# A change to a kernel

A Trainium2 kernel in raw Bass. Each change is traced through the code before it is run; then its result is given, and at the end why.

## The inputs

The reference program's inputs, by name, type and shape:

~~~text
x: float32 [512, 512]
src: int32 [16384]
dst: int32 [16384]
edge_type_4: int32 [16384]
edge_weight: float32 [16384]
L0_gnn_W: float32 [512, 512]
L0_gnn_b: float32 [512]
L0_gnn_diffusion_weights: float32 [4]
L1_gnn_W_self: float32 [512, 512]
L1_gnn_b_self: float32 [512]
L1_gnn_W_rel: float32 [4, 512, 512]
L1_gnn_b_rel: float32 [4, 512]
L1_gnn_ln1_g: float32 [512]
L1_gnn_ln1_b: float32 [512]
L1_gnn_ln2_g: float32 [512]
L1_gnn_ln2_b: float32 [512]
L1_gnn_W_ffn1: float32 [512, 1024]
L1_gnn_b_ffn1: float32 [1024]
L1_gnn_W_ffn2: float32 [1024, 512]
L1_gnn_b_ffn2: float32 [512]
L2_gnn_weight: float32 [512, 512]
L2_gnn_bias: float32 [512]
L3_gnn_Wl1: float32 [512, 512]
L3_gnn_bl1: float32 [512]
L3_gnn_Wr1: float32 [512, 512]
L3_gnn_Wl2: float32 [512, 512]
L3_gnn_bl2: float32 [512]
L3_gnn_Wr2: float32 [512, 512]
~~~

## The kernel

This version passes the check below. Parts that the changes do not touch are left out, as marked.

~~~python
from contextlib import ExitStack
import concourse.bass as bass
from concourse import mybir
F32 = mybir.dt.float32
F32R = mybir.dt.float32r
BF16 = mybir.dt.bfloat16
F16 = mybir.dt.float16
I32 = mybir.dt.int32
ALU = mybir.AluOpType
ACT = mybir.ActivationFunctionType
AX = mybir.AxisListType
PE, DVE = mybir.EngineType.PE, mybir.EngineType.DVE
P = 128
N = 512
D = 512
E = 16384
R = 4
NT = N // P
KT = D // P
CH = E // P
V = 3
WD = P // (V * R + 1)
NW = -(-N // WD)
WC = 4
WK = R * WD
WM = V * WK + WD
OUT_R = R + 1
GROUP = 4
UNROLL = 2 * GROUP
RING = UNROLL
LAST = NW - 1
LEAD = CH // 8
PACE = (CH - LEAD) // LAST
F1 = 2 * D
GT = F1 // P
EPS = 1e-5
HOPS = 3
assert N == D and WM <= P and LAST % UNROLL == 0 and LEAD + PACE * LAST == CH and E % P == 0
def gnn_program(nc, x_in, src_in, dst_in, typ_in, wgt_in, w0_in, b0_in, dw_in, wself_in, bself_in, wrel_in, brel_in,
                g1_in, be1_in, g2_in, be2_in, wf1_in, bf1_in, wf2_in, bf2_in, w2_in, b2_in,
                wl1_in, bl1_in, wr1_in, wl2_in, bl2_in, wr2_in, out):
    with ExitStack() as keep:
        def sem(name):
            return keep.enter_context(nc.semaphore(name))
        def sb(name, shape, dt):
            return keep.enter_context(nc.sbuf_tensor(name, shape, dt))
        wall = sb("wall", [P, OUT_R, NT, N], F32)
        x = sb("x", [P, NT, D], F32)
        ident = sb("ident", [P, P], F32)
        ones = sb("ones", [P, P], F32)
        psum = [keep.enter_context(nc.psum_tensor(f"bank{i}", [P, 512], F32)) for i in range(8)]
        eye = sb("eye", [P, 2 * N - P], F32)
        eps = sb("eps", [P, 1], F32)
        slow_flag = sb("slow_flag", [P, 1], I32)
        def load_flag(engine, kind):
            return engine.to_reg(nc.values_load_multi_w_load_instructions(
                slow_flag[0:1, 0:1], [kind], min_val=0, max_val=1,
                skip_runtime_bounds_check_because="the chip writes 0 or 1")[1][0])
# ... lines 59 to 63 left out
def build_matrices(nc, sem, wall, x, ident, ones, eye, eps, slow_flag, load_flag, psum, x_in, src_in, dst_in, typ_in,
                   wgt_in, w0_in, b0_in):
    with ExitStack() as ctx:
        def sb(name, shape, dt):
            return ctx.enter_context(nc.sbuf_tensor(name, shape, dt))
        src_hot = sb("src_hot", [P, CH, N], BF16)
        win = sb("win", [P, RING, WC, WM], BF16)
        key_hot = sb("key_hot", [P, RING, WC, WK], BF16)
        z_sb = sb("z_sb", [P, GROUP, N], F32)
        key_iota = sb("key_iota", [P, R, N], F16)
        key_t = sb("key_t", [P, CH], F32)
        src_t = sb("src_t", [P, CH], F32)
        dst_t = sb("dst_t", [P, CH], F32)
        parts = sb("parts", [P, CH, V], F32)
        win_lo = sb("win_lo", [P, NW], F32)
        next_dst_i = sb("next_dst_i", [P, 1], I32)
        next_dst = sb("next_dst", [P, 1], F32)
        viol = sb("viol", [P, 4], F32)
        first_chunk = sb("first_chunk", [P, NW], I32)
        b0 = sb("b0", [P, D], F32)
        whole = wall[:].rearrange("p r t n -> p (r t n)")
        room = [whole[:, i * OUT_R * N:(i + 1) * OUT_R * N] for i in range(NT)]
        key_iota_i = room[0][:, 0:R * N].bitcast(I32)
        h_t = z_sb
        w0 = room[2][:, 0:KT * D].rearrange("p (k n) -> p k n", k=KT)
        h = room[3][:, 0:NT * D].rearrange("p (t n) -> p t n", t=NT)
        taken = [0]
        def small(*shape):
            size = 1
            for n in shape:
                size *= n
            ap = room[1][:, taken[0]:taken[0] + size]
            taken[0] += size
            return ap.rearrange("p (a b) -> p a b", a=shape[0]) if len(shape) == 2 else ap
        e_int = small(3, P).bitcast(I32)
        e_wgt = small(P)
        e_f32 = small(3, P)
        wgt_t = small(CH)
        rest = small(2, CH)
        part_b = small(V, CH // 2).bitcast(BF16)
        chunk_cmp = small(2, NW)
        disorder = small(P)
        span = small(3, NW)
        stats = small(NT, 6)
        mean_var = small(NT, 2)
        std, rstd, shift = small(NT), small(NT), small(NT)
        slow_src, slow_key, zeros = src_hot[:, 0, :], src_hot[:, 1:2 + V, :], src_hot[:, 2 + V, :]
        dst_loaded, src_loaded, typ_loaded, wgt_loaded = (sem(f"{n}_loaded") for n in ("dst", "src", "typ", "wgt"))
        x_loaded = [sem(f"x{t}_loaded") for t in range(NT)]
        w0_loaded, b0_loaded = sem("w0_loaded"), sem("b0_loaded")
        next_set, next_loaded = sem("next_set"), sem("next_loaded")
        const_set, const_ready = sem("const_set"), sem("const_ready")
        iota_ready, eye_set = sem("iota_ready"), sem("eye_set")
        edges_ready, edges_t_ready = sem("edges_ready"), sem("edges_t_ready")
        cmp_ready, cmp_sum_ready, plan_ready = sem("cmp_ready"), sem("cmp_sum_ready"), sem("plan_ready")
        chain_sem = sem("build_chain")
        var_ready, std_ready, shift_ready, h_ready = sem("var0_ready"), sem("std0_ready"), sem("shift0_ready"), sem("h0_ready")
        t_ready, t_out, proj_ready, proj_out = sem("h0_t_ready"), sem("h0_t_out"), sem("proj_ready"), sem("proj_out")
        proj_biased, counts_t_ready = sem("proj_biased"), sem("counts_t_ready")
        hot_ready, key_hot_ready, dst_hot_ready, win_ready = (
            sem("hot_ready"), sem("key_hot_ready"), sem("dst_hot_ready"), sem("win_ready"))
        z_ready, z_copied, z_t_ready, summed, counted = (
            sem("z_ready"), sem("z_copied"), sem("z_t_ready"), sem("summed"), sem("counted"))
        slow_free, slow_ready, slow_sum, slow_out = sem("slow_free"), sem("slow_ready"), sem("slow_sum"), sem("slow_out")
        slow_cnt, slow_cnt_out, slow_zero = sem("slow_cnt"), sem("slow_cnt_out"), sem("slow_zero")
        z_bank = proj_bank = psum[0:4]
        z_t_bank = psum[4:8]
        t_bank, edge_bank, cmp_bank = psum[4:6], psum[6], psum[7]
        chunked = "(c e) -> c e"
        def load_starts(kind, w, n):
            return nc.values_load_multi_w_load_instructions(
                first_chunk[0:1, bass.ds(w, n)], [kind], min_val=0, max_val=CH - WC,
                skip_runtime_bounds_check_because="clamped to that on the chip")[1]
        def columns(w):
            return slice(N - WD, N) if w is LAST else bass.ds(w * WD, WD)
        block = ctx.enter_context(nc.Block())
        @block.sync
        def _(sp):
            sp.dma_start(e_int[:, 0, :], dst_in.rearrange(chunked, e=P)).then_inc(dst_loaded, 16)
            for t in range(NT):
                sp.dma_start(x[:, t, :], x_in[t * P:(t + 1) * P, :]).then_inc(x_loaded[t], 16)
            sp.dma_start(w0, w0_in.rearrange("(k p) n -> p k n", p=P)).then_inc(w0_loaded, 16)
        @block.gpsimd
        def _(pool):
            pool.memset(next_dst_i[:], N).then_inc(next_set, 1)
            pool.memset(ident[:], 0.0).then_inc(const_set, 1)
            pool.memset(ones[:], 1.0).then_inc(const_ready, 1)
            pool.memset(eps[:], EPS).then_inc(const_ready, 1)
            pool.iota(win_lo[:], pattern=[[WD, NW]], base=0, channel_multiplier=0,
                      allow_small_or_imprecise_dtypes=True).then_inc(const_set, 1)
            pool.wait_ge(const_set, 2)
            pool.memset(win_lo[:, LAST:NW], float(N - WD)).then_inc(const_ready, 1)
            pool.affine_select(out=ident[:], in_=ident[:], compare_op=ALU.not_equal, fill=1.0, base=0,
                               pattern=[[-1, P]], channel_multiplier=1).then_inc(const_ready, 1)
            pool.iota(key_iota_i, pattern=[[1, R * N]], base=0, channel_multiplier=0).then_inc(iota_ready, 1)
            pool.wait_ge(iota_ready, 1)
            pool.tensor_copy(key_iota[:].rearrange("p r n -> p (r n)"), key_iota_i).then_inc(iota_ready, 1)
            pool.dma_start(b0[:], b0_in.partition_broadcast(P)).then_inc(b0_loaded, 16)
            pool.memset(eye[:], 0.0).then_inc(eye_set, 1)
            pool.wait_ge(eye_set, 1)
            pool.affine_select(out=eye[:], in_=eye[:], compare_op=ALU.not_equal, fill=1.0, base=N - P,
                               pattern=[[-1, 2 * N - P]], channel_multiplier=1).then_inc(eye_set, 1)
            pool.wait_ge(plan_ready, 2)
            slow = load_flag(pool, mybir.EngineType.Pool)
            def weigh(w, n):
                starts = load_starts(mybir.EngineType.Pool, w, n)
                for j in range(n):
                    pool.wait_ge(key_hot_ready, w + j + 1)
                    pool.wait_ge(dst_hot_ready, w + j + 1)
                    hot = key_hot[:, j, :, :].unsqueeze(2).broadcast_to([P, WC, V, WK])
                    wgt = parts[:, bass.ds(starts[j], WC), :].unsqueeze(3).broadcast_to([P, WC, V, WK])
                    pool.tensor_tensor(win[:, j, :, 0:V * WK].rearrange("p c (v k) -> p c v k", v=V), hot, wgt, ALU.mult)\
                        .then_inc(win_ready, 1)
            with pool.If_eq(slow, 0):
                weigh(0, UNROLL)
                with pool.Fori(1, LAST // UNROLL) as i:
                    weigh(i * UNROLL, UNROLL)
                weigh(LAST, 1)
            pool.wait_ge(b0_loaded, 16)
            for m in range(NT):
                pool.wait_ge(proj_out, m + 1)
                pool.tensor_tensor(x[:, m, :], x[:, m, :], b0[:], ALU.add).then_inc(proj_biased, 1)
        @block.scalar
        def _(act):
            act.dma_start(e_int[:, 1, :], src_in.rearrange(chunked, e=P)).then_inc(src_loaded, 16)
            act.dma_start(e_int[:, 2, :], typ_in.rearrange(chunked, e=P)).then_inc(typ_loaded, 16)
            act.wait_ge(next_set, 1)
            act.dma_start(next_dst_i[0:CH - 1, :], dst_in.rearrange(chunked, e=P)[1:CH, 0:1],
                          allow_slow_non_contiguous=True).then_inc(next_loaded, 16)
            act.dma_start(e_wgt, wgt_in.rearrange(chunked, e=P)).then_inc(wgt_loaded, 16)
            act.wait_ge(const_ready, 4)
            def empty(t):
                act.wait_ge(t_ready, t + 1)
                act.activation(h_t[:, :, t * P:(t + 1) * P], t_bank[t % 2][:].rearrange("p (k n) -> p k n", k=KT),
                               ACT.Copy).then_inc(t_out, 1)
            for t in range(NT):
                act.wait_ge(var_ready, t + 1)
                act.activation(std[:, t:t + 1], mean_var[:, t, 1:2], ACT.Sqrt, bias=eps[:]).then_inc(std_ready, 1)
                act.wait_ge(shift_ready, t + 1)
                act.activation(h[:, t, :], x[:, t, :], ACT.Relu, bias=shift[:, t:t + 1], scale=rstd[:, t:t + 1])\
                    .then_inc(h_ready, 1)
                if t > 0:
                    empty(t - 1)
            empty(NT - 1)
            for m in range(NT):
                act.wait_ge(proj_ready, m + 1)
                act.activation(x[:, m, :], proj_bank[m][:], ACT.Copy).then_inc(proj_out, 1)
            act.wait_ge(plan_ready, 2)
            slow = load_flag(act, mybir.EngineType.Activation)
            def copy_sums(first, w, k):
                act.wait_ge(z_ready, w + 1)
                if not first:
                    act.wait_ge(z_t_ready, w - GROUP + 1)
                act.activation(z_sb[0:WM, k, :], z_bank[k][0:WM, :], ACT.Copy).then_inc(z_copied, 1)
            def copy_counts(w, k):
                act.wait_ge(summed, w + 1)
                got = z_t_bank[k][:, NT * V * WK:NT * WM].rearrange("p (t d) -> p t d", t=NT)
                act.activation(wall[:, R, :, columns(w)], got, ACT.Copy).then_inc(counted, 1)
            def pass_of_windows(first, i):
                for side in range(2):
                    w0 = i * UNROLL + side * GROUP
                    if not first:
                        for k in range(GROUP):
                            copy_counts(w0 - 2 * GROUP + k, k)
                    for k in range(GROUP):
                        copy_sums(first and side == 0, w0 + k, k)
            with act.If_eq(slow, 0):
                pass_of_windows(True, 0)
                with act.Fori(1, LAST // UNROLL) as i:
                    pass_of_windows(False, i)
                for k in range(GROUP):
                    copy_counts(LAST - 2 * GROUP + k, k)
                copy_sums(False, LAST, 0)
                for k in range(GROUP):
                    copy_counts(LAST - GROUP + k, k)
                act.wait_ge(counted, LAST)
                copy_counts(LAST, 0)
        @block.vector
        def _(dve):
            links = [0]
            def link(ins):
                links[0] += 1
                ins.then_inc(chain_sem, 1)
                dve.wait_ge(chain_sem, links[0])
            dve.wait_ge(dst_loaded, 16)
            dve.tensor_copy(e_f32[:, 0, :], e_int[:, 0, :]).then_inc(edges_ready, 1)
            dve.wait_ge(src_loaded, 16)
            dve.tensor_copy(e_f32[:, 1, :], e_int[:, 1, :]).then_inc(edges_ready, 1)
            dve.wait_ge(typ_loaded, 16)
            dve.scalar_tensor_tensor(e_f32[:, 2, :], e_int[:, 2, :], float(N), e_int[:, 0, :], ALU.mult, ALU.add)\
                .then_inc(edges_ready, 1)
            dve.wait_ge(edges_ready, 1)
            dve.wait_ge(const_ready, 3)
            dve.tensor_scalar(chunk_cmp[:, 0, :], win_lo[:], e_f32[:, 0, P - 1:P], None, ALU.is_gt).then_inc(cmp_ready, 1)
            link(dve.tensor_scalar(span[:, 0, :], win_lo[:], float(WD), None, ALU.add))
            dve.tensor_scalar(chunk_cmp[:, 1, :], span[:, 0, :], e_f32[:, 0, 0:1], None, ALU.is_gt).then_inc(cmp_ready, 1)
            dve.wait_ge(next_loaded, 16)
            link(dve.tensor_copy(next_dst[:], next_dst_i[:]))
            dve.tensor_tensor(viol[:, 1:2], e_f32[:, 0, P - 1:P], next_dst[:], ALU.is_gt).then_inc(cmp_ready, 1)
            link(dve.tensor_tensor(disorder[:, 0:P - 1], e_f32[:, 0, 0:P - 1], e_f32[:, 0, 1:P], ALU.is_gt))
            dve.tensor_reduce(viol[:, 0:1], disorder[:, 0:P - 1], AX.X, ALU.add).then_inc(cmp_ready, 1)
            def scale_and_shift(t):
                dve.wait_ge(std_ready, t + 1)
                link(dve.reciprocal(rstd[:, t:t + 1], std[:, t:t + 1]))
                dve.tensor_scalar(shift[:, t:t + 1], mean_var[:, t, 0:1], rstd[:, t:t + 1], -1.0, ALU.mult, ALU.mult)\
                    .then_inc(shift_ready, 1)
            for t in range(NT):
                dve.wait_ge(x_loaded[t], 16)
                link(dve.bn_stats(stats[:, t, :], x[:, t, :]))
                dve.bn_aggr(mean_var[:, t, :], stats[:, t, :]).then_inc(var_ready, 1)
                if t > 0:
                    scale_and_shift(t - 1)
            scale_and_shift(NT - 1)
            dve.wait_ge(edges_t_ready, 4)
            dve.tensor_copy(src_t[:], edge_bank[:, 0:P]).then_inc(edges_ready, 1)
            dve.tensor_copy(key_t[:], edge_bank[:, P:2 * P]).then_inc(edges_ready, 1)
            dve.tensor_copy(dst_t[:], edge_bank[:, 3 * P:4 * P]).then_inc(edges_ready, 1)
            link(dve.tensor_copy(wgt_t, edge_bank[:, 2 * P:3 * P]))
            link(dve.tensor_copy(part_b[:, 0, :], wgt_t))
            link(dve.tensor_tensor(rest[:, 0, :], wgt_t, part_b[:, 0, :], ALU.subtract))
            link(dve.tensor_copy(part_b[:, 1, :], rest[:, 0, :]))
            link(dve.tensor_tensor(rest[:, 1, :], rest[:, 0, :], part_b[:, 1, :], ALU.subtract))
            link(dve.tensor_copy(part_b[:, 2, :], rest[:, 1, :]))
            link(dve.tensor_copy(parts[:].rearrange("p c v -> p v c"), part_b))
            dve.wait_ge(cmp_sum_ready, 1)
            link(dve.tensor_scalar(span[:, 0, :], cmp_bank[:, 0:NW], float(CH - WC), None, ALU.min))
            dve.tensor_copy(first_chunk[:], span[:, 0, :]).then_inc(plan_ready, 1)
            link(dve.scalar_tensor_tensor(span[:, 2, :], win_lo[:], -float(PACE) / WD, span[:, 0, :], ALU.mult, ALU.add))
            link(dve.tensor_tensor(span[:, 1, :], cmp_bank[:, NW:2 * NW], span[:, 0, :], ALU.subtract))
            link(dve.scalar_tensor_tensor(span[:, 2, :], span[:, 2, :], float(LEAD + PACE - 2 * WC), span[:, 1, :],
                                          ALU.subtract, ALU.max))
            link(dve.tensor_scalar(span[:, 2, :], span[:, 2, :], float(WC), None, ALU.is_gt))
            link(dve.tensor_reduce(viol[:, 2:3], span[:, 2, :], AX.X, ALU.add))
            link(dve.tensor_copy(viol[:, 3:4], cmp_bank[:, 2 * NW:2 * NW + 1]))
            link(dve.tensor_tensor(span[:, 1, 0:1], viol[:, 2:3], viol[:, 3:4], ALU.add))
            dve.tensor_scalar(slow_flag[:], span[:, 1, 0:1], 0.0, None, ALU.is_gt).then_inc(plan_ready, 1)
            dve.wait_ge(plan_ready, 2)
            slow = load_flag(dve, DVE)
            dve.wait_ge(iota_ready, 2)
            dve.wait_ge(edges_ready, 6)
            def source_hot(n):
                dve.tensor_scalar(src_hot[:, bass.ds(n, 1), :].squeeze(1), key_iota[:, 0, :], src_t[:, bass.ds(n, 1)], None,
                                  ALU.is_equal).then_inc(hot_ready, 1)
            def window(first, w, place, start):
                if w is not LAST:
                    for c in range(PACE):
                        source_hot(w * PACE + LEAD + c)
                if not first:
                    dve.wait_ge(z_ready, w - RING + 1)
                here = bass.ds(start, WC)
                key = key_t[:, here].unsqueeze(2).unsqueeze(3).broadcast_to([P, WC, R, WD])
                want = key_iota[:, :, columns(w)].unsqueeze(1).broadcast_to([P, WC, R, WD])
                dve.tensor_tensor(key_hot[:, place, :, :].rearrange("p c (r d) -> p c r d", r=R), key, want, ALU.is_equal)\
                    .then_inc(key_hot_ready, 1)
                dst = dst_t[:, here].unsqueeze(2).broadcast_to([P, WC, WD])
                want = key_iota[:, 0, columns(w)].unsqueeze(1).broadcast_to([P, WC, WD])
                dve.tensor_tensor(win[:, place, :, V * WK:WM], dst, want, ALU.is_equal).then_inc(dst_hot_ready, 1)
            def sum_parts(w, k):
                dve.wait_ge(z_t_ready, w + 1)
                got = z_t_bank[k][:, 0:NT * V * WK].rearrange("p (v r d) -> p r d v", v=V, d=WD)
                dve.tensor_reduce(wall[:, 0:R, :, columns(w)].rearrange("p r t d -> p (r t) d"),
                                  got, AX.X, ALU.add).then_inc(summed, 1)
            def pass_of_windows(first, sums, i):
                starts = load_starts(DVE, i * UNROLL, UNROLL)
                for side in range(2):
                    if side >= sums:
                        for k in range(GROUP):
                            sum_parts(i * UNROLL + (side - 3) * GROUP + k, k)
                    for j in range(side * GROUP, (side + 1) * GROUP):
                        window(first, i * UNROLL + j, j, starts[j])
            with dve.If_eq(slow, 0):
                for c in range(LEAD):
                    source_hot(c)
                pass_of_windows(True, 2, 0)
                pass_of_windows(False, 1, 1)
                with dve.Fori(2, LAST // UNROLL) as i:
                    pass_of_windows(False, 0, i)
                start, = load_starts(DVE, LAST, 1)
                for k in range(GROUP):
                    sum_parts(LAST - 3 * GROUP + k, k)
                window(False, LAST, 0, start)
# ... lines 345 to 348 left out
            with dve.If_ne(slow, 0):
                dve.memset(zeros, 0.0).then_inc(slow_zero, 1)
                dve.memset(slow_src, 0.0).then_inc(slow_free, 1)
                with dve.Fori(0, R) as r:
                    with dve.Fori(0, CH) as c:
# ... lines 354 to 356 left out
                        for v in range(V):
                            dve.tensor_scalar(slow_key[:, v, :], key_iota[:, bass.ds(r, 1), :].squeeze(1),
                                              key_t[:, bass.ds(c, 1)], parts[:, bass.ds(c, 1), v], ALU.is_equal, ALU.mult)\
                                .then_inc(slow_ready, 1)
                        dve.tensor_scalar(slow_key[:, V, :], key_iota[:, bass.ds(r, 1), :].squeeze(1),
                                          key_t[:, bass.ds(c, 1)], None, ALU.is_equal).then_inc(slow_ready, 1)
                    dve.wait_ge(slow_sum, r + 1)
                    for t in range(NT):
                        dve.tensor_copy(wall[:, bass.ds(r, 1), t, :].squeeze(1), psum[t][:]).then_inc(slow_out, 1)
                dve.wait_ge(slow_cnt, 1)
                for t in range(NT):
                    dve.tensor_copy(wall[:, R, t, :], psum[NT + t][:]).then_inc(slow_cnt_out, 1)
        @block.tensor
        def _(pe):
            pe.wait_ge(const_ready, 4)
            pe.wait_ge(edges_ready, 2)
            pe.transpose(edge_bank[:, 0:P], e_f32[:, 1, :], ident[:]).then_inc(edges_t_ready, 1)
            pe.wait_ge(edges_ready, 3)
            pe.transpose(edge_bank[:, P:2 * P], e_f32[:, 2, :], ident[:]).then_inc(edges_t_ready, 1)
            pe.wait_ge(wgt_loaded, 16)
            pe.transpose(edge_bank[:, 2 * P:3 * P], e_wgt, ident[:]).then_inc(edges_t_ready, 1)
            pe.wait_ge(cmp_ready, 4)
            pe.transpose(edge_bank[:, 3 * P:4 * P], e_f32[:, 0, :], ident[:]).then_inc(edges_t_ready, 1)
            pe.matmul(cmp_bank[:, 0:2 * NW], ones[:], chunk_cmp.rearrange("p a w -> p (a w)"), start=True, stop=True)
            pe.matmul(cmp_bank[:, 2 * NW:2 * NW + 1], ones[:], viol[:, 0:1], start=False, stop=False, skip_group_check=True)
            pe.matmul(cmp_bank[:, 2 * NW:2 * NW + 1], ones[:], viol[:, 1:2], start=False, stop=True, skip_group_check=True)\
                .then_inc(cmp_sum_ready, 1)
            def fill_h(t):
                pe.wait_ge(h_ready, t + 1)
                if t >= 2:
                    pe.wait_ge(t_out, t - 1)
                for k in range(KT):
                    ins = pe.transpose(t_bank[t % 2][:, k * P:(k + 1) * P], h[:, t, k * P:(k + 1) * P], ident[:])
                ins.then_inc(t_ready, 1)
            fill_h(0)
            fill_h(1)
            pe.wait_ge(w0_loaded, 16)
            for m in range(NT):
                pe.wait_ge(t_out, m + 1)
                for k in range(KT):
                    ins = pe.matmul(proj_bank[m][:], h_t[:, k, m * P:(m + 1) * P], w0[:, k, :],
                                    start=(k == 0), stop=(k == KT - 1))
                ins.then_inc(proj_ready, 1)
                if m + 2 < NT:
                    fill_h(m + 2)
            pe.wait_ge(plan_ready, 2)
            slow = load_flag(pe, PE)
            def sums(first, w, k, place, start):
                pe.wait_ge(win_ready, w + 1)
                pe.wait_ge(hot_ready, CH if w is LAST else w * PACE + LEAD + PACE)
                if first:
                    pe.wait_ge(proj_out, k + 1)
                else:
                    pe.wait_ge(z_copied, w - GROUP + 1)
                for c in range(WC):
                    ins = pe.matmul(z_bank[k][0:WM, :], win[:, place, c, :],
                                    src_hot[:, bass.ds(start + c, 1), :].squeeze(1), start=(c == 0), stop=(c == WC - 1))
                ins.then_inc(z_ready, 1)
            def turn(first, w, k):
                pe.wait_ge(z_copied, w + 1)
                if not first:
                    pe.wait_ge(counted, w - GROUP + 1)
                blocks = z_t_bank[k][:, 0:NT * WM].rearrange("p (b t d) -> p b t d", t=NT, d=WD)
                for t in range(NT):
                    ins = pe.transpose(blocks[:, :, t, :], z_sb[0:WM, k, t * P:(t + 1) * P], ident[0:WM, 0:WM])
                ins.then_inc(z_t_ready, 1)
            def pass_of_windows(first, i):
                starts = load_starts(PE, i * UNROLL, UNROLL)
                for side in range(2):
                    w0 = i * UNROLL + side * GROUP
                    for k in range(GROUP):
                        sums(first and side == 0, w0 + k, k, side * GROUP + k, starts[side * GROUP + k])
                    for k in range(GROUP):
                        if not (first and side == 0):
                            turn(first, w0 - GROUP + k, k)
            def transpose_counts():
                for t in range(NT):
                    for s in range(NT):
                        ins = pe.transpose(psum[t][:, s * P:(s + 1) * P], wall[:, R, s, t * P:(t + 1) * P], ident[:])
                ins.then_inc(counts_t_ready, 1)
# ... lines 437 to 473 left out
FILLS = ([(H_REL, t) for t in range(NT)] + [(H_FFN, t) for t in range(NT)] + [(WL1, t) for t in range(NT)]
         + [(WR1, t) for t in range(NT)] + [(WL2, 0)] + [(H_GCN, t) for t in range(NT)] + [(WL2, t) for t in range(1, NT)]
         + [(what, t) for what in (H_SAGE1, WR2, H_SAGE2) for t in range(NT)])
def use_of(what, t):
    return FILLS.index((what, t))
def run_blocks(nc, sem, wall, x, ident, ones, eye, eps, load_flag, psum, x_in, dw_in, wself_in, bself_in, wrel_in, brel_in,
               g1_in, be1_in, g2_in, be2_in, wf1_in, bf1_in, wf2_in, bf2_in, w2_in, b2_in,
               wl1_in, bl1_in, wr1_in, wl2_in, bl2_in, wr2_in, out):
    with ExitStack() as ctx:
        def sb(name, shape, dt):
            return ctx.enter_context(nc.sbuf_tensor(name, shape, dt))
        slots = sb("slots", [P, 8, KT * D], F32)
        def place(n, k=KT):
            return slots[:, n:n + k // KT, :].rearrange("p a (k n) -> p (a k) n", k=KT)
# ... lines 488 to 496 left out
        def sage(q, k):
            return wall[:, q, k, :]
# ... lines 499 to 513 left out
        stats = sb("stats", [P, NT, 6], F32)
        mean_var = sb("mean_var", [P, NT, 2], F32)
        std = sb("std", [P, NT], F32)
        rstd = sb("rstd", [P, NT], F32)
        shift = sb("shift", [P, NT], F32)
# ... lines 519 to 536 left out
        TO_REL, MID, OUT_FFN, TO_GCN, TO_SAGE = range(5)
        NORMS = 5
        var_ready = [sem(f"var_ready{n}") for n in range(NORMS)]
        std_ready = [sem(f"std_ready{n}") for n in range(NORMS)]
        shift_ready = [sem(f"shift_ready{n}") for n in range(NORMS)]
# ... lines 542 to 558 left out
        main, t_bank, cnt_bank, misc_bank = psum[0:4], psum[4:6], psum[6], psum[7]
# ... lines 560 to 562 left out
        def row(ap):
            return ap.partition_broadcast(P)
        def tiled(ap, p=P):
            return ap.rearrange("(k p) n -> p k n", p=p)
        block = ctx.enter_context(nc.Block())
        @block.sync
        def _(sp):
            sp.dma_start(dw[:], row(dw_in)).then_inc(dw_loaded, 16)
            sp.dma_start(wself, tiled(wself_in)).then_inc(wself_loaded, 16)
            for to, of in ((bself, bself_in), (g1, g1_in), (be1, be1_in), (g2, g2_in), (be2, be2_in), (bf2, bf2_in)):
                sp.dma_start(to, row(of)).then_inc(rows_loaded, 16)
            for r in range(R):
                sp.dma_start(brel[r], row(brel_in[r])).then_inc(rel_rows_loaded, 16)
            sp.dma_start(bf1[:], bf1_in.rearrange("(g p) -> p g", p=P), allow_slow_non_contiguous=True)\
                .then_inc(bf1_loaded, 16)
            sp.wait_ge(lo_ready, NT)
            sp.wait_ge(acc_ready, NT)
            sp.dma_start(x[:], tiled(x_in)).then_inc(x_again_loaded, 16)
            for r in range(R):
                sp.dma_start(wrel[r], tiled(wrel_in[r])).then_inc(wrel_loaded[r], 16)
            sp.wait_ge(msg_ready, R * NT)
            sp.dma_start(wf1, tiled(wf1_in)).then_inc(wf1_loaded, 16)
            sp.dma_start(wf2, tiled(wf2_in)).then_inc(wf2_loaded, 16)
            sp.wait_ge(agg_ready, NT)
            sp.dma_start(sage_raw[0], tiled(wl1_in)).then_inc(sage_loaded[0], 16)
            sp.dma_start(w2, tiled(w2_in)).then_inc(w2_loaded, 16)
            sp.wait_ge(up_ready, GT)
            sp.dma_start(sage_raw[1], tiled(wr1_in)).then_inc(sage_loaded[1], 16)
            sp.dma_start(sage_raw[2], tiled(wl2_in)).then_inc(sage_loaded[2], 16)
            sp.wait_ge(down_ready, NT)
            sp.dma_start(sage_raw[3], tiled(wr2_in)).then_inc(sage_loaded[3], 16)
            for m in range(NT):
                sp.wait_ge(sage_out[1], m + 1)
                sp.dma_start(out[m * P:(m + 1) * P, :], x[:, m, :]).then_inc(out_stored, 16)
            sp.wait_ge(out_stored, 16 * NT)
        @block.gpsimd
        def _(pool):
            for t in range(NT):
                pool.wait_ge(hi_ready, t + 1)
                pool.tensor_tensor(lo[0][:, t, :], x[:, t, :], hi[0][:, t, :].bitcast(F32), ALU.subtract)\
                    .then_inc(lo_ready, 1)
            pool.tensor_tensor(wgt_sum, wall[:, 0, :, :], wall[:, 1, :, :], ALU.add).then_inc(wgt_add, 1)
            for r in range(2, R):
                pool.wait_ge(wgt_add, r - 1)
                pool.tensor_tensor(wgt_sum, wgt_sum, wall[:, r, :, :], ALU.add).then_inc(wgt_add, 1)
            pool.wait_ge(wgt_add, R - 1)
            pool.tensor_tensor(wgt_sum[:, 0:2, :], wgt_sum[:, 0:2, :], wgt_sum[:, 2:4, :], ALU.add).then_inc(wgt_add, 1)
            pool.wait_ge(wgt_add, R)
            pool.tensor_tensor(wgt_sum[:, 0, :], wgt_sum[:, 0, :], wgt_sum[:, 1, :], ALU.add).then_inc(wgt_add, 1)
            pool.tensor_copy(cnt_r[:], wall[:, R, :, :]).then_inc(cnt_r_ready, 1)
            pool.wait_ge(rows_loaded, 16 * 6)
            for t in range(NT):
                pool.wait_ge(t_ready, use_of(H_REL, t) + 1)
                pool.tensor_tensor(h[:, t, :], h[:, t, :], bself, ALU.add).then_inc(self_biased, 1)
                pool.wait_ge(h_ready[TO_REL], t + 1)
                pool.tensor_tensor(x[:, t, :], x[:, t, :], be2, ALU.add).then_inc(ln2_biased, 1)
            pool.wait_ge(msg_out, R * NT)
            for to, of in ((b2, b2_in), (bl1, bl1_in), (bl2, bl2_in)):
                pool.dma_start(to, row(of)).then_inc(late_rows_loaded, 16)
            for t in range(NT):
                pool.wait_ge(t_ready, use_of(H_FFN, t) + 1)
                pool.tensor_tensor(h[:, t, :], h[:, t, :], bf2, ALU.add).then_inc(ffn_biased, 1)
            pool.wait_ge(late_rows_loaded, 16 * 3)
            for t in range(NT):
                pool.wait_ge(h_ready[TO_GCN], t + 1)
                pool.tensor_tensor(x[:, t, :], x[:, t, :], b2, ALU.add).then_inc(gcn_biased, 1)
            for t in range(NT):
                pool.wait_ge(h_ready[TO_SAGE], t + 1)
                pool.wait_ge(split_hi[0], t + 1)
                pool.tensor_tensor(lo[1][:, t, :], h[:, t, :], hi[1][:, t, :].bitcast(F32), ALU.subtract)\
                    .then_inc(split_ready[0], 1)
            for t in range(NT):
                pool.tensor_tensor(x[:, t, :], x[:, t, :], bl2, ALU.add).then_inc(sage_biased, 1)
        @block.scalar
        def _(act):
            def root(n, t):
                act.wait_ge(var_ready[n], t + 1)
                act.activation(std[:, t:t + 1], mean_var[:, t, 1:2], ACT.Sqrt, bias=eps[:]).then_inc(std_ready[n], 1)
            def norm_relu(n, t):
                act.wait_ge(shift_ready[n], t + 1)
                act.activation(h[:, t, :], x[:, t, :], ACT.Relu, bias=shift[:, t:t + 1], scale=rstd[:, t:t + 1])\
                    .then_inc(h_ready[n], 1)
            def empty(use, to):
                act.wait_ge(t_ready, use + 1)
                act.activation(to, t_bank[use % 2][:].rearrange("p (a n) -> p a n", n=to.shape[-1]) if len(to.shape) == 3
                               else t_bank[use % 2][:], ACT.Copy).then_inc(t_out, 1)
            def empty_h(what, t):
                empty(use_of(what, t), h_t[:, :, t * P:(t + 1) * P])
            def empty_sage(what, q, k):
                empty(use_of(what, k), sage(q, k))
# ... lines 653 to 664 left out
            act.wait_ge(deg_ready, 1)
            act.activation(deg_root[:], out_deg[:], ACT.Sqrt).then_inc(deg_root_ready, 1)
            root(MID, 0)
            root(MID, 1)
# ... lines 669 to 718 left out
        def _(dve):
            links = [0]
            def link(ins):
                links[0] += 1
                ins.then_inc(chain_sem, 1)
                dve.wait_ge(chain_sem, links[0])
            def moments(n, t, rows):
                link(dve.bn_stats(stats[:, t, :], rows))
                dve.bn_aggr(mean_var[:, t, :], stats[:, t, :]).then_inc(var_ready[n], 1)
            def inverse_std(n, t):
                dve.wait_ge(std_ready[n], t + 1)
                link(dve.reciprocal(rstd[:, t:t + 1], std[:, t:t + 1]))
            def scale_and_shift(n, t):
                inverse_std(n, t)
                dve.tensor_scalar(shift[:, t:t + 1], mean_var[:, t, 0:1], rstd[:, t:t + 1], -1.0, ALU.mult, ALU.mult)\
                    .then_inc(shift_ready[n], 1)
            def affine_norm(n, t, rows, gain, plus, to):
                inverse_std(n, t)
                link(dve.scalar_tensor_tensor(rows, rows, mean_var[:, t, 0:1], gain, ALU.subtract, ALU.mult))
                return dve.scalar_tensor_tensor(to, rows, rstd[:, t:t + 1], plus, ALU.mult, ALU.add)
            def eye_of(t):
                return eye[:, N - P - t * P:2 * N - P - t * P]
# ... lines 741 to 745 left out
            link(dve.tensor_scalar(inv_row[:], row_sum[:], 1.0, None, ALU.max))
            dve.reciprocal(inv_row[:], inv_row[:]).then_inc(inv_row_ready, 1)
            dve.wait_ge(cnt_ready, 1)
            dve.tensor_scalar(inv_cnt[:], in_bank[:], 1.0, None, ALU.max).then_inc(cnt_kept, 1)
            dve.wait_ge(dw_loaded, 16)
            dve.wait_ge(inv_row_ready, 1)
            for i in range(HOPS):
                link(dve.tensor_scalar(dw_inv[:, i, :], inv_row[:], dw[:, i + 1:i + 2], None, ALU.mult))
            for m in range(NT):
                dve.tensor_scalar(h[:, m, :], x[:, m, :], dw[:, 0:1], None, ALU.mult).then_inc(acc_ready, 1)
            for i in range(1, HOPS + 1):
                for m in range(NT):
                    rows = hop_bank[i][m]
                    if i < HOPS:
                        dve.wait_ge(hi_ready, i * NT + m + 1)
                        dve.scalar_tensor_tensor(lo[i % 2][:, m, :], rows[:], inv_row[:, m:m + 1],
                                                 hi[i % 2][:, m, :].bitcast(F32), ALU.mult, ALU.subtract).then_inc(lo_ready, 1)
                    else:
                        dve.wait_ge(hop_ready, (i - 1) * NT + m + 1)
# ... lines 765 to 774 left out
            link(dve.tensor_scalar(wgt_deg[:], deg_bank[:, 0:NT], 1.0, None, ALU.max))
            dve.reciprocal(inv_wgt[:], wgt_deg[:]).then_inc(wgt_deg_out, 1)
            for m in range(NT):
                dve.wait_ge(self_ready, m + 1)
                dve.wait_ge(self_biased, m + 1)
                dve.tensor_tensor(h[:, m, :], main[m][:], h[:, m, :], ALU.add).then_inc(self_out, 1)
            for t in range(NT):
                link(dve.tensor_scalar(both_ways[:, t % 2, :], count[t], 0.0, None, ALU.is_gt))
                link(dve.tensor_reduce(out_deg[:, t:t + 1], both_ways[:, t % 2, :], AX.X, ALU.add))
            dve.tensor_scalar(out_deg[:], out_deg[:], 1.0, None, ALU.add).then_inc(deg_ready, 1)
            dve.wait_ge(rel_rows_loaded, 16 * R)
            for r in range(R):
# ... lines 787 to 789 left out
            dve.wait_ge(cnt_kept, 1)
            dve.reciprocal(inv_cnt[:], inv_cnt[:]).then_inc(inv_cnt_ready, 1)
            dve.wait_ge(deg_root_ready, 1)
            dve.reciprocal(inv_root[:], deg_root[:]).then_inc(inv_root_ready, 1)
            dve.wait_ge(wgt_deg_out, 1)
            for m in range(NT):
# ... lines 796 to 812 left out
            def gcn_adjacency(t):
                dve.wait_ge(cnt_t_ready, t + 1)
                half = misc_bank if t % 2 else cnt_bank
                dve.scalar_tensor_tensor(adj[:, t, :], half[:], 0.0, eye_of(t), ALU.is_gt, ALU.add).then_inc(adj_ready, 1)
            dve.wait_ge(inv_root_ready, 1)
            for half in range(2):
# ... lines 819 to 821 left out
                for m in pair:
                    dve.wait_ge(sup_hi, m + 1)
                    dve.scalar_tensor_tensor(lo[0][:, m, :], main[m][:], inv_root[:, m:m + 1], hi[0][:, m, :].bitcast(F32),
                                             ALU.mult, ALU.subtract).then_inc(sup_out, 1)
            def split_rows(t):
                dve.wait_ge(relu_ready, t + 1)
                dve.wait_ge(split_hi[1], t + 1)
                dve.tensor_tensor(lo[0][:, t, :], h[:, t, :], hi[0][:, t, :].bitcast(F32), ALU.subtract)\
                    .then_inc(split_ready[1], 1)
# ... lines 831 to 839 left out
            for layer in range(2):
                for k in range(KT):
                    dve.wait_ge(mean_ready[layer], k + 1)
                    dve.tensor_tensor(agg_t[layer][:, k, :], main[k][:], inv_cnt[:], ALU.mult).then_inc(mean_out[layer], 1)
                for m in range(NT):
                    dve.wait_ge(sage_ready[layer], m + 1)
# ... lines 846 to 858 left out
            def fill(use, blocks):
                if use >= 2:
                    pe.wait_ge(t_out, use - 1)
                for i, b in enumerate(blocks):
                    ins = pe.transpose(t_bank[use % 2][:, i * P:(i + 1) * P], b, ident[:])
                ins.then_inc(t_ready, 1)
            def fill_h(what, t, ready):
                pe.wait_ge(ready, t + 1)
                fill(use_of(what, t), [h[:, t, k * P:(k + 1) * P] for k in range(KT)])
            def fill_sage(what, q, k):
                pe.wait_ge(sage_loaded[q], 16)
                fill(use_of(what, k), [sage_raw[q][:, o, k * P:(k + 1) * P] for o in range(KT)])
            def transposed(what, t):
                pe.wait_ge(t_out, use_of(what, t) + 1)
            def product(bank, pairs, start=True, stop=True):
                for i, (left, right) in enumerate(pairs):
                    ins = pe.matmul(bank, left, right, start=start and i == 0, stop=stop and i == len(pairs) - 1)
                return ins
            def tile(t):
                return slice(t * P, (t + 1) * P)
            def rows_by(weight, m):
                return [(h_t[:, k, tile(m)], weight[:, k, :]) for k in range(KT)]
            def transpose_counts(tiles):
                for t in tiles:
                    if t >= 2:
                        pe.wait_ge(adj_ready, NT + t - 1)
                    bank = misc_bank if t % 2 else cnt_bank
                    for s in range(NT):
                        ins = pe.transpose(bank[:, tile(s)], count[s][:, tile(t)], ident[:])
                    ins.then_inc(cnt_t_ready, 1)
# ... lines 889 to 891 left out
                def hop(m, s):
                    ins = product(hop_bank[i][m][:], [(adj[:, s, tile(m)], part[src][:, s, :]) for part in (hi, lo)],
                                  start=(s == 0), stop=(s == NT - 1))
                    if s == NT - 1:
                        ins.then_inc(hop_ready, 1)
# ... lines 897 to 944 left out
            def up(g, nodes):
                return product(main[g % 4][:, nodes], [(wf1[:, k, tile(g)], h_t[:, k, nodes]) for k in range(KT)])
# ... lines 947 to 987 left out
            def gcn(m, s):
                ins = product(main[m][:], [(adj[:, s, tile(m)], part[0][:, s, :]) for part in (hi, lo)],
                              start=(s == 0), stop=(s == NT - 1))
                if s == NT - 1:
                    ins.then_inc(gcn_ready, 1)
# ... lines 993 to 1003 left out
            def means(layer, exact):
                for k in range(KT):
                    if exact:
                        pairs = [(part[1 - layer][:, s, tile(k)], cnt_r[:, s, :]) for s in range(NT) for part in (hi, lo)]
                    else:
                        pairs = [(h[:, s, tile(k)], count[s]) for s in range(NT)]
                    product(main[k][:], pairs).then_inc(mean_ready[layer], 1)
                    if layer == 0:
                        fill_sage(WR2, 3, k)
# ... lines 1013 to 1015 left out
                def own(m):
                    transposed(what, m)
                    product(sage_bank[m][:], [(h_t[:, k, tile(m)], sage(wr, k)) for k in range(KT)], stop=False)
# ... lines 1019 to 1049 left out
_INS = ['x', 'src', 'dst', 'edge_type_4', 'edge_weight', 'L0_gnn_W', 'L0_gnn_b', 'L0_gnn_diffusion_weights',
# ... lines 1051 to 1053 left out
def kernel(**inputs):
# ... lines 1055 to 1060 left out
    for name in _INS:
        a = _np.ascontiguousarray(inputs[name])
        arrays[f"in_{name}"] = a
        args.append(nc.dram_tensor(f"in_{name}", a.shape, _mybir.dt.from_np(a.dtype), kind="ExternalInput").ap())
    args.append(nc.dram_tensor("out", (N, D), F32, kind="ExternalOutput").ap())
# ... lines 1066 to 1069 left out
~~~

## The check

Each version is built for the chip and then run in the instruction-level simulator with its race detector on. The run must end, and the outputs must be finite and agree with the reference within bounds. A version can fail by a data race, a semaphore race, a deadlock, NaN or inf, wrong values, a read of memory that it has not written, or a refusal by the build. The simulator fills memory that was never written with NaN and refuses most reads of bytes that still belong to an earlier tile.

## Change 1, to the kernel above

~~~diff
--- before.py
+++ after.py
@@ -83,7 +83,7 @@
         b0 = sb("b0", [P, D], F32)
         whole = wall[:].rearrange("p r t n -> p (r t n)")
         room = [whole[:, i * OUT_R * N:(i + 1) * OUT_R * N] for i in range(NT)]
-        key_iota_i = room[0][:, 0:R * N].bitcast(I32)
+        iota_i = room[0][:, 0:N].bitcast(I32)
         h_t = z_sb
         w0 = room[2][:, 0:KT * D].rearrange("p (k n) -> p k n", k=KT)
         h = room[3][:, 0:NT * D].rearrange("p (t n) -> p t n", t=NT)
@@ -107,6 +107,7 @@
         stats = small(NT, 6)
         mean_var = small(NT, 2)
         std, rstd, shift = small(NT), small(NT), small(NT)
+        eps_root = small(1)
         slow_src, slow_key, zeros = src_hot[:, 0, :], src_hot[:, 1:2 + V, :], src_hot[:, 2 + V, :]
         dst_loaded, src_loaded, typ_loaded, wgt_loaded = (sem(f"{n}_loaded") for n in ("dst", "src", "typ", "wgt"))
         x_loaded = [sem(f"x{t}_loaded") for t in range(NT)]
@@ -155,9 +156,7 @@
             pool.memset(win_lo[:, LAST:NW], float(N - WD)).then_inc(const_ready, 1)
             pool.affine_select(out=ident[:], in_=ident[:], compare_op=ALU.not_equal, fill=1.0, base=0,
                                pattern=[[-1, P]], channel_multiplier=1).then_inc(const_ready, 1)
-            pool.iota(key_iota_i, pattern=[[1, R * N]], base=0, channel_multiplier=0).then_inc(iota_ready, 1)
-            pool.wait_ge(iota_ready, 1)
-            pool.tensor_copy(key_iota[:].rearrange("p r n -> p (r n)"), key_iota_i).then_inc(iota_ready, 1)
+            pool.iota(iota_i, pattern=[[1, N]], base=0, channel_multiplier=0).then_inc(iota_ready, 1)
             pool.dma_start(b0[:], b0_in.partition_broadcast(P)).then_inc(b0_loaded, 16)
             pool.memset(eye[:], 0.0).then_inc(eye_set, 1)
             pool.wait_ge(eye_set, 1)
@@ -192,6 +191,7 @@
                           allow_slow_non_contiguous=True).then_inc(next_loaded, 16)
             act.dma_start(e_wgt, wgt_in.rearrange(chunked, e=P)).then_inc(wgt_loaded, 16)
             act.wait_ge(const_ready, 4)
+            act.activation(eps_root, eps[:], ACT.Sqrt)
             def empty(t):
                 act.wait_ge(t_ready, t + 1)
                 act.activation(h_t[:, :, t * P:(t + 1) * P], t_bank[t % 2][:].rearrange("p (k n) -> p k n", k=KT),
@@ -247,11 +247,26 @@
                 dve.wait_ge(chain_sem, links[0])
             dve.wait_ge(dst_loaded, 16)
             dve.tensor_copy(e_f32[:, 0, :], e_int[:, 0, :]).then_inc(edges_ready, 1)
+            dve.wait_ge(iota_ready, 1)
+            dve.tensor_copy(key_iota[:, 0, :], iota_i).then_inc(iota_ready, 1)
             dve.wait_ge(src_loaded, 16)
             dve.tensor_copy(e_f32[:, 1, :], e_int[:, 1, :]).then_inc(edges_ready, 1)
+            dve.wait_ge(iota_ready, 2)
+            for r in range(1, R):
+                dve.tensor_scalar(key_iota[:, r, :], key_iota[:, 0, :], float(r * N), None, ALU.add).then_inc(iota_ready, 1)
             dve.wait_ge(typ_loaded, 16)
             dve.scalar_tensor_tensor(e_f32[:, 2, :], e_int[:, 2, :], float(N), e_int[:, 0, :], ALU.mult, ALU.add)\
                 .then_inc(edges_ready, 1)
+            def moments(t):
+                dve.wait_ge(x_loaded[t], 16)
+                link(dve.bn_stats(stats[:, t, :], x[:, t, :]))
+                dve.bn_aggr(mean_var[:, t, :], stats[:, t, :]).then_inc(var_ready, 1)
+            def scale_and_shift(t):
+                dve.wait_ge(std_ready, t + 1)
+                link(dve.reciprocal(rstd[:, t:t + 1], std[:, t:t + 1]))
+                dve.tensor_scalar(shift[:, t:t + 1], mean_var[:, t, 0:1], rstd[:, t:t + 1], -1.0, ALU.mult, ALU.mult)\
+                    .then_inc(shift_ready, 1)
+            moments(0)
             dve.wait_ge(edges_ready, 1)
             dve.wait_ge(const_ready, 3)
             dve.tensor_scalar(chunk_cmp[:, 0, :], win_lo[:], e_f32[:, 0, P - 1:P], None, ALU.is_gt).then_inc(cmp_ready, 1)
@@ -262,20 +277,19 @@
             dve.tensor_tensor(viol[:, 1:2], e_f32[:, 0, P - 1:P], next_dst[:], ALU.is_gt).then_inc(cmp_ready, 1)
             link(dve.tensor_tensor(disorder[:, 0:P - 1], e_f32[:, 0, 0:P - 1], e_f32[:, 0, 1:P], ALU.is_gt))
             dve.tensor_reduce(viol[:, 0:1], disorder[:, 0:P - 1], AX.X, ALU.add).then_inc(cmp_ready, 1)
-            def scale_and_shift(t):
-                dve.wait_ge(std_ready, t + 1)
-                link(dve.reciprocal(rstd[:, t:t + 1], std[:, t:t + 1]))
-                dve.tensor_scalar(shift[:, t:t + 1], mean_var[:, t, 0:1], rstd[:, t:t + 1], -1.0, ALU.mult, ALU.mult)\
-                    .then_inc(shift_ready, 1)
-            for t in range(NT):
-                dve.wait_ge(x_loaded[t], 16)
-                link(dve.bn_stats(stats[:, t, :], x[:, t, :]))
-                dve.bn_aggr(mean_var[:, t, :], stats[:, t, :]).then_inc(var_ready, 1)
-                if t > 0:
-                    scale_and_shift(t - 1)
-            scale_and_shift(NT - 1)
+            scale_and_shift(0)
+            def source_hot(n):
+                dve.tensor_scalar(src_hot[:, bass.ds(n, 1), :].squeeze(1), key_iota[:, 0, :], src_t[:, bass.ds(n, 1)], None,
+                                  ALU.is_equal).then_inc(hot_ready, 1)
+            dve.wait_ge(edges_t_ready, 1)
+            dve.tensor_copy(src_t[:], edge_bank[:, 0:P]).then_inc(edges_ready, 1)
+            dve.wait_ge(edges_ready, 4)
+            for t in range(1, NT):
+                moments(t)
+                for c in range((t - 1) * LEAD // NT, t * LEAD // NT):
+                    source_hot(c)
+                scale_and_shift(t)
             dve.wait_ge(edges_t_ready, 4)
-            dve.tensor_copy(src_t[:], edge_bank[:, 0:P]).then_inc(edges_ready, 1)
             dve.tensor_copy(key_t[:], edge_bank[:, P:2 * P]).then_inc(edges_ready, 1)
             dve.tensor_copy(dst_t[:], edge_bank[:, 3 * P:4 * P]).then_inc(edges_ready, 1)
             link(dve.tensor_copy(wgt_t, edge_bank[:, 2 * P:3 * P]))
@@ -299,11 +313,8 @@
             dve.tensor_scalar(slow_flag[:], span[:, 1, 0:1], 0.0, None, ALU.is_gt).then_inc(plan_ready, 1)
             dve.wait_ge(plan_ready, 2)
             slow = load_flag(dve, DVE)
-            dve.wait_ge(iota_ready, 2)
+            dve.wait_ge(iota_ready, R + 1)
             dve.wait_ge(edges_ready, 6)
-            def source_hot(n):
-                dve.tensor_scalar(src_hot[:, bass.ds(n, 1), :].squeeze(1), key_iota[:, 0, :], src_t[:, bass.ds(n, 1)], None,
-                                  ALU.is_equal).then_inc(hot_ready, 1)
             def window(first, w, place, start):
                 if w is not LAST:
                     for c in range(PACE):
@@ -332,7 +343,7 @@
                     for j in range(side * GROUP, (side + 1) * GROUP):
                         window(first, i * UNROLL + j, j, starts[j])
             with dve.If_eq(slow, 0):
-                for c in range(LEAD):
+                for c in range((NT - 1) * LEAD // NT, LEAD):
                     source_hot(c)
                 pass_of_windows(True, 2, 0)
                 pass_of_windows(False, 1, 1)
~~~

### Trace

1. The hunks, in order.
- H1: `key_iota_i` (2048 columns of `room[0]`) becomes `iota_i`, 512 int32 columns.
- H2: new `eps_root = small(1)` in `room[1]`.
- H3: Pool keeps one `iota` (`iota_ready` to 1) and loses its wait and its copy into `key_iota`.
- H4: a new ACT `Sqrt` of `eps` into `eps_root`, with no increment.
- H5: DVE builds `key_iota` and raises `iota_ready`; `moments` and `scale_and_shift` are defined early; `moments(0)` moves up.
- H6: the copy `edge_bank[:, 0:P]` to `src_t` moves up behind `edges_t_ready >= 1`; `source_hot` calls go between the norm steps.
- H7: the late wait becomes `iota_ready >= R + 1`.
- H8: the lead loop in `If_eq` starts at `(NT - 1) * LEAD // NT`.

2. Constants. P = 128, N = 512, NT = 4, CH = 128, WD = 128 // 13 = 9, NW = 57, LAST = 56, LEAD = 16, PACE = 2. The assert gives 16 + 2·56 = 128 = CH. `edge_bank` is `psum[6]`, one tensor of 512 fp32 columns, which is 2 KiB per partition: one bank on all 128 partitions.

3. Room for `eps_root`. `room[1]` has OUT_R·N = 2560 columns. Taken: 384 + 128 + 384 + 128 + 256 + 192 + 114 + 128 + 171 + 24 + 8 + 12 = 1929. `eps_root` is column 1929, inside the room and overlapping no other small.

4. The new `Sqrt`. It reads `eps` after `act.wait_ge(const_ready, 4)`; Pool makes exactly four increments, the `eps` memset among them. Does its write collide with a later write of `wall`? Column 2560 + 1929 = 4489 lies in `wall[:, 2, ...]` (4096 to 6143), which DVE's `sum_parts` writes later. The activation has no increment of its own. DVE does wait on `std_ready`, raised by the ACT instructions behind it. The Trainium skill, "PSUM — Partial Sum Buffer", calls the ScalarE queue strict FIFO. How the detector treats this write is not settled by the printed lines; it stays a minor, much later possibility.

5. `key_iota`. Pool writes `iota_i` and raises `iota_ready` to 1. DVE waits for 1, copies to `key_iota[:, 0, :]` (2), waits for 2, then writes rows 1 to 3 (3, 4, 5). Values reach 511 + 1536 = 2047, exact in fp16. The value 2 can only come from the copy, as the three adds are issued behind that wait. `source_hot` reads row 0 only, covered by the wait for 2. The final wait is R + 1 = 5, the full count. Pool's following `dma_start(b0...)` and `memset(eye...)` touch nothing the removed wait guarded. `room[0]` is overwritten as `wall` only after `plan_ready`, which DVE raises behind those waits.

6. Deadlock? DVE `moments(0)` needs `x_loaded[0]`, an unconditional DMA. `scale_and_shift(0)` needs `std_ready >= 1`; ACT gives it after `var_ready >= 1` and `const_ready >= 4`. The four `cmp_ready` increments come before it. `edges_t_ready >= 1` needs `edges_ready >= 2`, already issued. In the loop, t = 1: ACT does `h[0]` (needs `shift_ready` 1, given), then `Sqrt` 1 on `var_ready` 2. At t = 2, ACT first runs `empty(0)`, needing `t_ready` 1 from `fill_h(0)`; PE reaches it after `cmp_ready >= 4` and `h_ready >= 1`, neither waiting on later DVE work. t = 3 needs `empty(1)` from `fill_h(1)`, which waits on `h_ready` 2. No cycle forms.

7. `edges_ready`. Increments, all on DVE: dst copy, src copy, key, `src_t` copy, then `key_t` and `dst_t`. When `dve.wait_ge(edges_ready, 4)` is issued only four increments exist, so 4 means `src_t` is written. The later wait for 6 is the full count.

8. `hot_ready`. t = 1 gives c = 0..3, t = 2 gives 4..7, t = 3 gives 8..11; the `If_eq` loop gives 12..15. Window 0 adds 16 and 17, so PE's wait of 18 for w = 0 still matches, and the total is 128. On the slow path `zeros` is `src_hot[:, 5, :]`, now written earlier by `source_hot(5)`; linked DVE instructions and `plan_ready` stand between that write and the memset. Part of the slow path is left out and is not judged.

9. The moved copy. PE writes `edge_bank` four times:
- `pe.transpose(edge_bank[:, 0:P], ...)`, `edges_t_ready` 1;
- after `edges_ready >= 3`, columns 128..255, count 2;
- after `wgt_loaded`, columns 256..383, count 3;
- after `cmp_ready >= 4`, columns 384..511, count 4.

The passing code read the bank only behind `dve.wait_ge(edges_t_ready, 4)`. The new read, `dve.tensor_copy(src_t[:], edge_bank[:, 0:P])`, stands behind `dve.wait_ge(edges_t_ready, 1)`. Its own bytes, columns 0..127, are complete at count 1, so it is no read of unwritten memory.

10. Is the read ordered against transposes 2 to 4 of the same bank? After them: DVE would need a wait that implies their completion. Between `cmp_ready` and the copy it waits on `std_ready >= 1` (ACT, dependent on `var_ready` and `const_ready` only), on `chain_sem`, and on `edges_t_ready >= 1`. None carries a later PE write. Before them: PE would need a wait that implies the copy's completion, such as one on the copy's increment, the fourth of `edges_ready`. PE waits for 2 and 3, then `wgt_loaded` and `cmp_ready >= 4`, all raised by instructions ahead of the copy or by DMA. So three PE writes and one DVE read of `psum[6]` are unordered in both directions.

11. Do disjoint columns save it? The Trainium skill, "PSUM — Partial Sum Buffer", states that two engines on one bank and quadrant collide even at different columns, and that guarding must go by bank and quadrant, not address. Both sides cover partitions 0..127, so every quadrant is shared. The timing is also close: the fourth `cmp_ready` increment releases PE's last transpose, and DVE arrives at the copy two instructions later, after the reciprocal and the shift. A late `e_wgt` DMA would hold transposes 3 and 4 until about the same point. This is a PSUM bank conflict with no semaphore in the way.

12. Remaining places. `stats`, `mean_var`, `rstd` and `shift` keep per-tile columns and their waits. The int32 to fp16 copy and the fp16 add are SBUF operands on DVE at element-aligned offsets. `cmp_bank` is still read behind `cmp_sum_ready`. `gnn_program` and `kernel` are partly left out; nothing here rests on them.

13. Weighing. Space, counts, values and deadlock close in steps 3 to 8. The fault met first is the `src_t` copy out of bank 6, which lacks an ordering edge to PE's later transposes on every schedule. The unsignalled `eps_root` write ranks below it: later, and only possible. A pass would need the detector to track columns instead of banks, or to judge by timing alone. The forecast is a data race on `edge_bank`.

Verdict before the run: it fails with a data race (chance of passing: 17 in 100).

### Result

The version failed with a data race.

~~~text
PsumBankConflict: PSUM bank conflict (core 0): DVE READ(bank6) and the earlier PE WRITE(bank6) both use PSUM bank 6, partitions 0-31, and nothing orders them: the earlier instruction is PE instruction #4 and engine DVE is only synchronized with PE instructions through #1.
Prior Instruction I-1504 :  PE Matmult wait:S[cmp_ready]>=4 out=[dt.float32@bank6_set+384:[[512, 128], [1, 128]]] in=[dt.float32@ident_set:[[128, 128], [1, 128]], dt.float32@wall_set+3072:[[10240, 128], [1, 128]]] start_tensor_calc=True stop_tensor_calc=True is_transpose=True tile_size=(128, 128) tile_position=(0, 0)  update:S[edges_t_ready]++1
Current Instruction I-584 : DVE TensorCopy wait:S[edges_t_ready]>=1 out=[dt.float32@src_t_set:[[128, 128], [1, 128]]] in=[dt.float32@bank6_set:[[512, 128], [1, 128]]]  update:S[edges_ready]++1
~~~

## Trying a fix

Steps 9 to 11 found this: DVE I-584 copies bank 6 after `edges_t_ready` >= 1, so it is synchronized only through PE #1, while I-1504, PE #4, writes columns from 384. The repair can order all four transposes before the copy; a wait for 4 does so without another bank.

~~~diff
--- before.py
+++ after.py
@@ -282,5 +282,5 @@
                 dve.tensor_scalar(src_hot[:, bass.ds(n, 1), :].squeeze(1), key_iota[:, 0, :], src_t[:, bass.ds(n, 1)], None,
                                   ALU.is_equal).then_inc(hot_ready, 1)
-            dve.wait_ge(edges_t_ready, 1)
+            dve.wait_ge(edges_t_ready, 4)
             dve.tensor_copy(src_t[:], edge_bank[:, 0:P]).then_inc(edges_ready, 1)
             dve.wait_ge(edges_ready, 4)
~~~

Count 4 comes only from the fourth transpose, so none of the four transposes into bank 6 can overlap the `src_t` copy. Its needs, `const_ready` 4, `edges_ready` 3, `wgt_loaded` and `cmp_ready` 4, are all raised without work behind the new wait, so no cycle forms. The early `source_hot` calls stay between the norm steps. The remaining risk is a hidden second fault, such as the unsignalled `eps_root` write or a left-out line, and it looks small. Chance of passing: 91 in 100.

The patched version passed the check.

The run confirms that the copy behind count 4 passes the simulator's check; the patched version was not run on a chip. The patch cures the fault. It gives up the copy's overlap with transposes 2 to 4: `src_t`, and the `source_hot` and norm steps behind it, now also await `wgt_loaded`. The later wait for 4 is redundant. One way to keep the wait at 1 is to put the first transpose in a bank with no access by another engine that is unordered against the copy. All eight banks have users here, so that bank's own accesses would need the same check.

## Why change 1 failed

In the original kernel `dve.wait_ge(edges_t_ready, 4)` protected every read of `edge_bank`. The rule comes from the Trainium skill, "PSUM — Partial Sum Buffer": two engines must be kept apart by bank and quadrant, even on disjoint columns.

A chip would be harmed whenever the accesses overlap in time (not run): that page reports `PSUM_COLLISION`, status 1004 and mostly wrong read data, here `src_t`.

The trace in hindsight. Steps 10 and 11 decided it, and they hold in that finding.

Step 10 has a false word: "dependent on `var_ready` and `const_ready` only". ACT also waits on `next_set >= 1`. Pool raises it, so the finding stands. The sums 1929, 4489, 2047 and 128 recount correctly.

Step 4's doubt on the unsignalled `eps_root` write: the patched version keeps that write and the simulator does not object, which settles nothing about the chip. Step 8 left the partly unprinted slow path unjudged.

To carry over. When a read of a PSUM tensor is moved earlier and its wait count is lowered, list every access by another engine, read or write, to the same bank and quadrant, not just to the columns read, and find the wait that orders each one against the read.
